# A change to a kernel

A Trainium2 kernel in Tile. Each change is traced through the code before it is run; then its result is given, and at the end why.

## The inputs

The reference program's inputs, by name, type and shape:

~~~text
x: float32 [1250, 512]
src: int32 [21250]
dst: int32 [21250]
edge_attr_64: float32 [21250, 64]
L0_gnn_Wq: float32 [512, 2048]
L0_gnn_bq: float32 [2048]
L0_gnn_Wk: float32 [512, 2048]
L0_gnn_bk: float32 [2048]
L0_gnn_Wv: float32 [512, 2048]
L0_gnn_bv: float32 [2048]
L0_gnn_Wskip: float32 [512, 2048]
L0_gnn_bskip: float32 [2048]
L0_gnn_Wlin: float32 [2048, 512]
L0_gnn_blin: float32 [512]
L0_gnn_gamma: float32 [512]
L0_gnn_beta: float32 [512]
L0_ffn_gate_w: float32 [4, 512]
L0_ffn_thr_w: float32 [1, 512]
L0_ffn_fc1_w: float32 [4, 512, 512]
L0_ffn_lora_A: float32 [4, 512, 16]
L0_ffn_lora_B: float32 [4, 16, 512]
L0_ffn_fc2_w: float32 [4, 512, 512]
L1_gnn_u: float32 [1, 16]
L1_gnn_W1: float32 [576, 1024]
L1_gnn_b1: float32 [1024]
L1_gnn_W2: float32 [1024, 512]
L1_gnn_b2: float32 [512]
L1_ffn_Wq: float32 [512, 512]
L1_ffn_bq: float32 [512]
L1_ffn_Wk: float32 [512, 512]
L1_ffn_bk: float32 [512]
L1_ffn_Wv: float32 [512, 512]
L1_ffn_bv: float32 [512]
L1_ffn_Wo: float32 [512, 512]
L1_ffn_bo: float32 [512]
L1_ffn_g1: float32 [512]
L1_ffn_beta1: float32 [512]
L1_ffn_g2: float32 [512]
L1_ffn_beta2: float32 [512]
L1_ffn_Wg: float32 [512, 8]
L1_ffn_bg: float32 [8]
L1_ffn_W1: float32 [8, 512, 256]
L1_ffn_b1: float32 [8, 256]
L1_ffn_W2: float32 [8, 256, 512]
L1_ffn_b2: float32 [8, 512]
~~~

## The kernel

This version passes the check below. Parts that the changes do not touch are left out, as marked.

~~~python
import math
from contextlib import ExitStack
import concourse.bass as bass
import concourse.tile as tile
from concourse import mybir
from concourse._compat import with_exitstack
from concourse.bass import ds
from concourse.masks import make_identity
F32 = mybir.dt.float32
F16 = mybir.dt.float16
I32 = mybir.dt.int32
AF = mybir.ActivationFunctionType
OP = mybir.AluOpType
AX = mybir.AxisListType
PSUM = bass.MemoryType.PSUM
DRAM = bass.MemoryType.DRAM
P = 128
N = 1250
D = 512
NB = 10
NP = NB * P
# ... lines 22 to 25 left out
WR = 16
NW = NP // WR
WC = 3
# ... lines 29 to 31 left out
NG = NW // 2
# ... lines 33 to 35 left out
BIG = 1e30
EPS = 1e-5
SA = 4.0
SW = 32.0
SP = 4096.0
# ... lines 41 to 46 left out
def body(ctx: ExitStack, tc: tile.TileContext, A, out, dbg=None):
# ... lines 48 to 51 left out
    dram = ctx.enter_context(tc.tile_pool(name="dram", bufs=1, space=DRAM))
    psum_es = ctx.enter_context(ExitStack())
    psum = psum_es.enter_context(tc.tile_pool(name="psum", bufs=2, space=PSUM))
    small = ctx.enter_context(tc.tile_pool(name="small", bufs=4))
    def bank(tag, name):
        return psum.tile([P, 512], F32, name=name, tag=tag, bufs=2)
    def split(hi, lo, src, scale):
        first = nc.scalar.activation(hi, src, AF.Copy, scale=float(scale))
        nc.vector.scalar_tensor_tensor(lo, src, float(scale), hi, op0=OP.mult, op1=OP.subtract)
        return first
# ... lines 62 to 68 left out
    def split_bias(hi, lo, src, bias):
        nc.scalar.activation(hi, src, AF.Identity, bias=bias)
        nc.vector.scalar_tensor_tensor(lo, src, bias, hi, op0=OP.add, op1=OP.subtract)
    def split_relu(hi, lo, src):
        nc.scalar.activation(hi, src, AF.Relu)
        nc.vector.scalar_tensor_tensor(lo, src, 0.0, hi, op0=OP.max, op1=OP.subtract)
    def mm3(ps, lh, ll, rh, rl, start, stop):
        nc.tensor.matmul(ps, lh, rh, start=start, stop=False)
        nc.tensor.matmul(ps, lh, rl, start=False, stop=False)
        nc.tensor.matmul(ps, ll, rh, start=False, stop=stop)
    minus_half = consts.tile([P, 1], F32)
    nc.vector.memset(minus_half, -0.5)
    def ln_stats(src, eps, tag, n=P):
        st = small.tile([P, 6], F32, name="st", tag=tag + "st")
        nc.vector.bn_stats(st[:n], src)
        mv = small.tile([P, 2], F32, name="mv", tag=tag + "mv")
        nc.vector.bn_aggr(mv[:n], st[:n])
        ve = small.tile([P, 1], F32, name="ve", tag=tag + "ve")
        nc.vector.tensor_scalar(ve[:n], mv[:n, 1:2], float(eps), None, op0=OP.add)
        rs = small.tile([P, 1], F32, name="rs", tag=tag + "rs")
        nc.gpsimd.tensor_tensor(rs[:n], ve[:n], minus_half[:n], op=OP.pow)
        return mv[:n, 0:1], rs[:n]
    def layernorm(dst, src, eps, tag, n=P):
        mu, rs = ln_stats(src, eps, tag, n)
        nc.vector.tensor_scalar(dst, src, mu, rs, op0=OP.subtract, op1=OP.mult)
    def norm_affine(dst, src, gamma, add, eps, tag, n=P, tmp=None):
        mu, rs = ln_stats(src, eps, tag, n)
        tmp = dst if tmp is None else tmp
        nc.vector.scalar_tensor_tensor(tmp, src, mu, gamma, op0=OP.subtract, op1=OP.mult)
        nc.vector.scalar_tensor_tensor(dst, tmp, rs, add, op0=OP.mult, op1=OP.add)
# ... lines 99 to 234 left out
    def fold(x, s, es):
# ... lines 236 to 239 left out
        tmp = wes.enter_context(tc.tile_pool(name="ftmp", bufs=1, side="right"))
        fes = wes.enter_context(ExitStack())
        one = fes.enter_context(tc.tile_pool(name="f1", bufs=1))
        two = fes.enter_context(tc.tile_pool(name="f2", bufs=2))
        man = wes.enter_context(ExitStack())
        man.enter_context(tc.manual_schedule())
        loaded, pieces = [], []
        live = Ctx()
        live.n = 0
# ... lines 249 to 258 left out
        def piece():
            assert not full()
            w, r, k, n, eye = loaded.pop(0)
            if w.t is None:
                w.t = spl.tile([P, 2, 4, D], F16, name="wspl", tag="spl")
                live.n += 1
            if eye:
                for q in range(n):
                    c = k + q
                    nc.vector.tensor_tensor(r[:, q, c * P:(c + 1) * P], r[:, q, c * P:(c + 1) * P], ident, op=OP.add)
            split(w.t[:, 0, k:k + n], w.t[:, 1, k:k + n], r[:, :n], SW)
            w.done = k + n
            ahead()
# ... lines 272 to 284 left out
        def columns():
# ... lines 286 to 291 left out
            bb = one.tile([P, 4, 4], F32, name="bb")
# ... lines 293 to 325 left out
        def norm_rows(b):
# ... lines 327 to 331 left out
            if b > 0:
                yr = two.tile([P, 2, D], F16, name="yr", bufs=3)
# ... lines 334 to 356 left out
        def alone(b):
# ... lines 358 to 362 left out
            nc.vector.scalar_tensor_tensor(ut, pr[:, :4], 1.0 / (SA * SW * math.sqrt(D)), x.cst, op0=OP.mult, op1=OP.add)
# ... lines 364 to 369 left out
        def rows(wl, h, brow):
            pb = bank("S", "pbr")
# ... lines 372 to 383 left out
        for k in range(4):
            for w, n in zip(qk[0], ("wqT", "wkT")):
                pieces.append((w, A[n], 0, k, 1, False))
# ... lines 387 to 396 left out
        next(ew)
# ... lines 398 to 401 left out
        def st():
            norm_stats(next(stats))
        def nr():
            norm_rows(next(norms))
        def ed():
            next(ew)
        def wi():
            next(wins)
# ... lines 410 to 413 left out
        for c, beside in enumerate(((st,), (ed, st), (columns,), (piece,))):
# ... lines 415 to 419 left out
        run(piece)
        for i in range(4):
            split(G[0][:, 0, i], G[0][:, 1, i], pgs[i], 1.0 / SW)
        vecs(*qk[0], 0)
        retire(*qk[0])
        beside = {1: ((piece, st), (piece, st), (piece, st), (piece, st), (st, st, st, norm_scales)),
                  2: ((wi, piece), (norm_shifts, piece, nr), (piece, nr, wi), (piece, nr), (nr, nr, ed)),
                  3: ((piece, nr), (piece, nr), (piece, nr), (piece, nr), (nr, nr, lora))}
        run(piece, piece, ed, wi, st)
# ... lines 429 to 453 left out
        split(cf[:, 0], cf[:, 1], pc[:64], 1.0 / SW)
# ... lines 455 to 460 left out
        nc.vector.tensor_scalar(brow, brow, SA * SW, None, op0=OP.mult)
        blocks = iter(range(NB))
        def more():
            if len(loaded) and not full():
                piece()
            b = next(blocks, None)
# ... lines 467 to 473 left out
        for q in range(4):
            s.tnext(q)
            piece()
        psk = [bank(t, "psk") for t in ("t", "t", "z", "z")]
        for h in range(4):
# ... lines 479 to 481 left out
            if h == 1:
                for g in range(2):
                    s.turn(g)
# ... lines 485 to 498 left out
        for i in range(4):
            split(x.sk[:, 0, i], x.sk[:, 1, i], psk[i], 1.0 / SW)
        split(x.brs[:, 0], x.brs[:, 1], brow, 1.0)
        wes.close()
    def counts(tmp, b, gsrc):
        cn = tmp.tile([P, 1], F32, name="cn")
        nc.vector.tensor_scalar(cn, gsrc[:, 2 * EA:], 1.0, None, op0=OP.max)
        nc.vector.reciprocal(cn, cn)
# ... lines 507 to 510 left out
        bb = slice(b * P, (b + 1) * P)
        nc.vector.tensor_tensor(gsrc[:, :EA], gsrc[:, :EA], gsrc[:, EA:2 * EA], op=OP.add)
        gh = tmp.tile([P, P], F16, name="gh")
        nc.scalar.activation(gh[:, :EA], gsrc[:, :EA], AF.Copy, scale=cn)
        nc.vector.scalar_tensor_tensor(gh[:, EA:], gsrc[:, :EA], cn, gh[:, :EA], op0=OP.mult, op1=OP.subtract)
        nc.sync.dma_start(ghd[bb, :], gh)
# ... lines 517 to 533 left out
    EPA = EPS * (SA * SW) ** 2
    def sparse(es, x):
# ... lines 536 to 539 left out
        U = one.tile([P, NG], F32, name="U")
# ... lines 541 to 545 left out
        TT = [one.tile([P, 2, 4, 8, WR, 4], F16, name="TT0")]
        xts = s.xts = [one.tile([P, 8, P], F16, name=f"xts{i}") for i in range(3)]
        XG = []
# ... lines 549 to 565 left out
        def load_u():
            uv = ud.rearrange("(g w d) h -> w (d h) g", w=2, d=WR)
            for w in range(2):
                nc.sync.dma_start(U[w * 64:w * 64 + 64], uv[w])
        def load_dst(b, slot=None):
# ... lines 571 to 579 left out
        def turn(g):
            nc.sync.dma_start_transpose(XT[g % 2].rearrange("p w c k e -> p (w c k) e"), XG[g % 4][:WP].rearrange("p w c n -> p (w c n)"))
        def tnext(q):
# ... lines 583 to 592 left out
            for m in range(4):
                h, j = divmod(4 * k + m, 4)
                src = ps[:, m * P:(m + 1) * P].rearrange("p (w d) -> p w d", d=WR)
                split_bias(t[:, 0, j, :, :, h], t[:, 1, j, :, :, h], src, TB[:, h, j:j + 1])
        def soft(g):
            t = TT[g // 4 % 2]
            ps = bank("S", "pS")
# ... lines 600 to 606 left out
            nc.vector.tensor_scalar(pe, DB[g % 2], rid[:, g:g + 1], -BIG, op0=OP.not_equal, op1=OP.mult)
            mx = small.tile([P, 1], F32, name="mx")
            nc.vector.tensor_tensor_reduce(pe, ps[:, :WE], pe, op0=OP.add, op1=OP.max, scale=1.0, scalar=-BIG, accum_out=mx)
            nm = small.tile([P, 1], F32, name="nm")
            nc.vector.tensor_scalar(nm, mx, -SC, 1e20, op0=OP.mult, op1=OP.min)
            eb = small.tile([P, 1], F32, name="eb")
            uu = U[:, g:g + 1]
            nc.vector.tensor_scalar(eb, nm, uu, uu, op0=OP.subtract, op1=OP.add)
            den = small.tile([P, 1], F32, name="den")
            nc.scalar.activation(pe, pe, AF.Exp, bias=eb, scale=SC, accum_out=den)
            rc = small.tile([P, 1], F32, name="rc")
            nc.vector.tensor_scalar(den, den, 1e-30, 1.0 / SP, op0=OP.max, op1=OP.mult)
            nc.vector.reciprocal(rc, den)
            p2 = ph
            pv = pe.rearrange("p (c e) -> p c e", c=WC)
            nc.scalar.activation(p2[:, 0, :, :WP], pv, AF.Copy, scale=rc)
            nc.vector.scalar_tensor_tensor(p2[:, 1, :, :WP], pv, rc, p2[:, 0, :, :WP], op0=OP.mult, op1=OP.subtract)
        def turn_p(g):
            nc.sync.dma_start_transpose(PTT[g % 2].rearrange("p a c n -> p (a c) n"), ph.rearrange("p a c n -> p (a c n)"))
        def loop():
            with ExitStack() as es:
                one = es.enter_context(tc.tile_pool(name="l1", bufs=1))
                two = es.enter_context(tc.tile_pool(name="l2", bufs=2))
                es.enter_context(tc.manual_schedule())
                XG.append(one.tile([P, 2, WC, 2 * D], F16, name="xg3"))
                TT.append(one.tile([P, 2, 4, 8, WR, 4], F16, name="TT1"))
# ... lines 633 to 635 left out
                def zgroup(g):
                    pt = PTT[g % 2]
                    ps = bank("z", "pz")
                    for c in range(WC):
                        for a, k in ((0, 0), (0, 1), (1, 0)):
                            for w in range(2):
                                ww = slice(w * 64, w * 64 + 64)
# ... lines 643 to 645 left out
                    split(ZR[g][:, 0], ZR[g][:, 1], ps, 1.0 / SP)
                def turn_z(g):
                    nc.sync.dma_start_transpose(ZT[g // 4 % 2][:, :, g % 4], ZR.pop(g).rearrange("p a n -> p (a n)"))
# ... lines 649 to 653 left out
                def outpart(b, h):
# ... lines 655 to 660 left out
                    if h == 3:
                        biases(ps, GT.pop(b), x.brs)
                        nc.gpsimd.tensor_tensor(FIN[b], FIN[b], bet, op=OP.add)
                def last(b):
                    ps, OUT[b] = PO.pop(b), FIN.pop(b)
                    norm_affine(OUT[b], ps, gam, OUT[b], EPA, "a", tmp=ps)
                def put(b):
                    nc.sync.dma_start(xad[b * P:(b + 1) * P, :], OUT.pop(b))
# ... lines 669 to 672 left out
                at = one.tile([P, AC, 2 * EA + 1], F16, name="at")
                nc.vector.memset(at[:, :, 2 * EA:], 1.0)
                WI, WA, RV, GT, OD = {}, {}, {}, {}, {}
                def attr_load(q):
# ... lines 677 to 680 left out
                    if k == 0:
                        RV[b] = nc.sync.value_load(x.sta[0:1, b:b + 1], min_val=0, max_val=E - w * P)
                        WI[b] = two.tile([P, AWIN[0]], I32, name="wi")
# ... lines 684 to 688 left out
                def attr_prep(q):
# ... lines 690 to 694 left out
                    if k == 0:
                        wf = two.tile([P, AWIN[0]], F32, name="wf")
                        nc.vector.tensor_scalar(wf[:, :w], WI[b][:, :w], float(-b * P), None, op0=OP.add)
                        WI[b] = wf
                    split(at[:, :n, :EA], at[:, :n, EA:2 * EA], WA[q][:, :n], SA)
# ... lines 700 to 702 left out
                def attrs(q):
# ... lines 704 to 707 left out
                    pg = bank("z", "pG")
                    for c in range(n):
                        nc.tensor.matmul(pg[:, :2 * EA + 1], OD[q][:, c], at[:, c], start=c == 0, stop=c == n - 1)
                    if k == 0:
                        GT[b] = one.tile([P, 2 * EA + 1], F32, name="gt")
                        nc.vector.tensor_copy(GT[b], pg[:, :2 * EA + 1])
                    else:
                        nc.vector.tensor_tensor(GT[b], GT[b], pg[:, :2 * EA + 1], op=OP.add)
# ... lines 716 to 721 left out
                for g in range(4 * NB + 6):
# ... lines 723 to 729 left out
                    if g + 2 < NG:
                        turn(g + 2)
# ... lines 732 to 742 left out
                    if k == 1 and 0 < b <= NB:
                        GT[b - 1] = turn_sel(two, GT[b - 1])
# ... lines 745 to 757 left out
        s.turn, s.tnext, s.soft, s.turn_p, s.loop = turn, tnext, soft, turn_p, loop
        return s
    def dense(x):
        with ExitStack() as es:
# ... lines 762 to 771 left out
            for b in range(NB):
# ... lines 773 to 775 left out
                def chunk(e0, k):
# ... lines 777 to 784 left out
                    split(at[:k, :EA], at[:k, EA:2 * EA], ca[:k], SA)
# ... lines 786 to 792 left out
                    for o, n in NSL:
                        ps = bank("S", "pF")
# ... lines 795 to 805 left out
                nc.vector.tensor_scalar(z, acc[:, :N], 0.0, -BIG, op0=OP.is_equal, op1=OP.mult)
                nc.scalar.activation(lt, acc[:, :N], AF.Ln, bias=tiny)
                nc.vector.scalar_tensor_tensor(lt, lt, 1.0 / SC, z, op0=OP.mult, op1=OP.add)
                nc.sync.dma_start(Ls[b * P:(b + 1) * P], lt)
                nc.sync.dma_start(Gs[b * P:(b + 1) * P], acc[:, N:])
        with ExitStack() as es:
            one = es.enter_context(tc.tile_pool(name="q1", bufs=1))
            two = es.enter_context(tc.tile_pool(name="q2", bufs=2))
            U = one.tile([P, NB, 4], F32, name="qU")
            nc.sync.dma_start(U, ud.rearrange("(b p) h -> p b h", p=P))
# ... lines 816 to 823 left out
            for h in range(4):
                for b in range(NB):
                    bb = slice(b * P, (b + 1) * P)
                    t = two.tile([P, 2, 4, P], F16, name="qT")
                    for j in range(4):
                        ps = bank("t", "qpT")
                        for c in range(4):
                            mm3(ps[:, :P], x.G[h][:, 0, c, j * P:(j + 1) * P], x.G[h][:, 1, c, j * P:(j + 1) * P],
                                xh[:, c, bb], xl[:, c, bb], c == 0, c == 3)
                        split_bias(t[:, 0, j], t[:, 1, j], ps[:, :P], x.TB[:, h, j:j + 1])
                    L = one.tile([P, N], F32, name="qL")
                    nc.sync.dma_start(L, Ls[bb])
                    m3 = small.tile([P, 3], F32, name="m3")
                    for k, (n0, n) in enumerate(NSL):
                        ps = bank("S", "qpS")
                        for j in range(4):
                            mm3(ps[:, :n], t[:, 0, j], t[:, 1, j], xh[:, j, n0:n0 + n], xl[:, j, n0:n0 + n], j == 0, j == 3)
                        nc.vector.tensor_tensor_reduce(L[:, n0:n0 + n], ps[:, :n], L[:, n0:n0 + n], op0=OP.add, op1=OP.max,
                                                       scale=1.0, scalar=-BIG, accum_out=m3[:, k:k + 1])
# ... lines 843 to 845 left out
                    nc.vector.tensor_scalar(nm, mx, -SC, 1e20, op0=OP.mult, op1=OP.min)
                    eb = small.tile([P, 1], F32, name="eb")
                    uu = U[:, b, h:h + 1]
                    nc.vector.tensor_scalar(eb, nm, uu, uu, op0=OP.subtract, op1=OP.add)
                    den = small.tile([P, 1], F32, name="den")
                    nc.scalar.activation(L, L, AF.Exp, bias=eb, scale=SC, accum_out=den)
                    rc = small.tile([P, 1], F32, name="rc")
                    nc.vector.tensor_scalar(den, den, 1e-30, 1.0 / SP, op0=OP.max, op1=OP.mult)
                    nc.vector.reciprocal(rc, den)
                    nc.scalar.activation(ph[:, 0, :N], L, AF.Copy, scale=rc)
                    nc.vector.scalar_tensor_tensor(ph[:, 1, :N], L, rc, ph[:, 0, :N], op0=OP.mult, op1=OP.subtract)
# ... lines 857 to 860 left out
                    for i in range(4):
                        xc = two.tile([P, NB, 2, P], F16, name="qxc")
# ... lines 863 to 868 left out
                        split(zt[:, 0, i], zt[:, 1, i], ps[:, :P], 1.0 / SP)
                    ps = bank("fo", "qpo")
                    for i in range(4):
                        if h == 0:
                            mm3(ps, xh[:, i, bb], xl[:, i, bb], x.sk[:, 0, i], x.sk[:, 1, i], i == 0, False)
                        mm3(ps, zt[:, 0, i], zt[:, 1, i], x.W[h][:, 0, i], x.W[h][:, 1, i], h > 0 and i == 0, i == 3 and h < 3)
                    acc = two.tile([P, D], F32, name="qacc")
                    if h > 0:
                        nc.sync.dma_start(acc, skd[bb, :])
                    if h == 3:
                        gt = two.tile([P, 2 * EA + 1], F32, name="qgt")
                        nc.sync.dma_start(gt, Gs[bb])
                        biases(ps, turn_sel(two, counts(two, b, gt)), x.brs)
                    if h == 0:
                        nc.scalar.activation(acc, ps, AF.Copy)
                    else:
                        nc.vector.tensor_tensor(acc, acc, ps, op=OP.add)
                    if h < 3:
                        nc.sync.dma_start(skd[bb, :], acc)
                    else:
                        xi = load_x(two, b, "qx")
                        nc.vector.tensor_tensor(xi, xi, bet, op=OP.add)
                        norm_affine(acc, acc, gam, xi, EPA, "a")
                        nc.sync.dma_start(xad[bb, :], acc)
# ... lines 893 to 896 left out
    late = ctx.enter_context(tc.tile_pool(name="late", bufs=1, side="right"))
# ... lines 898 to 900 left out
    yT = late.tile([P, 2, 4, NP], F16)
# ... lines 902 to 917 left out
    x4d = dram.tile([NP, D], F32, name="x4d")
    xcd = dram.tile([NP, D], F32, name="xcd")
    yd = dram.tile([NP, D], F32, name="yd")
    ymd = dram.tile([MT * P, D], F32, name="ymd")
    def load_w(pool, raws, name, src, nk, width, scale=SW, t=None, tag="rw"):
# ... lines 923 to 925 left out
        for k0 in range(0, nk, step):
# ... lines 927 to 930 left out
            if width > 512:
                for n0 in range(0, width, 512):
                    split(t[:, 0, k0, n0:n0 + 512], t[:, 1, k0, n0:n0 + 512], rr[:, 0, n0:n0 + 512], scale)
            else:
                w = 512 // width
                for k in range(k0, k1, w):
                    split(t[:, 0, k:k + w], t[:, 1, k:k + w], rr[:, k - k0:k - k0 + w], scale)
# ... lines 938 to 946 left out
    def rows2(pool, o, src, scale):
        q, n = o.shape[1], o.shape[2]
        r = pool.tile([q, n], F32, name="r2f", tag=f"r2f{q}_{n}")
        nc.sync.dma_start(r, src.rearrange("(q n) -> q n", n=n) if len(src.shape) == 1 else src)
        t = pool.tile([q, 2, n], F16, name="r2h", tag=f"r2h{q}_{n}")
        split(t[:, 0], t[:, 1], r, scale)
        for k in range(2):
            nc.sync.dma_start(o[k:k + 1], t[:, k])
    def norm_T(b, pool):
        y = pool.tile([P, D], F32, name="yn")
        layernorm(y, xs[:, b], EPS, "n")
        yr = pool.tile([P, 2, D], F16, name="yr")
        split(yr[:, 0], yr[:, 1], y, SA)
        nc.sync.dma_start_transpose(yT[:, :, :, b * P:(b + 1) * P].rearrange("p a k n -> p (a k) n"), yr.rearrange("p a n -> p (a n)"))
        return y
    def stage_b(es, raws, f1):
        one = es.enter_context(tc.tile_pool(name="b1", bufs=1))
        two = es.enter_context(tc.tile_pool(name="b2", bufs=2))
        sm = es.enter_context(tc.tile_pool(name="bsm", bufs=4))
# ... lines 966 to 968 left out
        split(gws[:, 0], gws[:, 1], gw, SW)
# ... lines 970 to 972 left out
        for e in range(4):
            split(las[:, e, :, 0], las[:, e, :, 1], la[:, e], SW)
        cf = one.tile([P, 2, D], F16, name="cf")
        nc.sync.dma_start(cf, cfd)
        norm_T(0, two)
        norm_T(1, two)
        for e in range(4):
            load_w(one, raws, "f1", A["fc1T"][e], 4, D, t=f1[e])
        def gate(b):
            bb = slice(b * P, (b + 1) * P)
            pg = bank("S", "pgt")
            for k in range(4):
                mm3(pg[:, :5], yT[:, 0, k, bb], yT[:, 1, k, bb], gws[:, 0, k], gws[:, 1, k], k == 0, k == 3)
            isc = 1.0 / (SA * SW)
            lg = sm.tile([P, 8], F32, name="lg")
            nc.vector.tensor_scalar(lg[:, :5], pg[:, :5], isc, None, op0=OP.mult)
            mx = sm.tile([P, 1], F32, name="gmx")
            nc.vector.tensor_reduce(mx, lg[:, :4], axis=AX.X, op=OP.max)
            nc.vector.tensor_scalar(lg[:, :4], lg[:, :4], mx, None, op0=OP.subtract)
            nc.vector.tensor_scalar(lg[:, 4:5], lg[:, 4:5], -1.0, 80.0, op0=OP.mult, op1=OP.min)
            ex = sm.tile([P, 8], F32, name="gex")
            nc.scalar.activation(ex[:, :5], lg[:, :5], AF.Exp)
            rr = sm.tile([P, 2], F32, name="grr")
            nc.vector.tensor_reduce(rr[:, 0:1], ex[:, :4], axis=AX.X, op=OP.add)
            nc.vector.tensor_scalar(rr[:, 1:2], ex[:, 4:5], 1.0, 4.0, op0=OP.add, op1=OP.mult)
            nc.vector.reciprocal(rr, rr)
            w = sm.tile([P, 4], F32, name="gw4")
            nc.vector.tensor_scalar(w, ex[:, :4], rr[:, 0:1], rr[:, 1:2], op0=OP.mult, op1=OP.subtract)
            nc.vector.tensor_scalar(w, w, 0.0, None, op0=OP.max)
            ws = sm.tile([P, 2], F32, name="gws2")
            nc.vector.tensor_reduce(ws[:, 0:1], w, axis=AX.X, op=OP.add)
            nc.vector.tensor_scalar(ws[:, 1:2], ws[:, 0:1], 0.0, None, op0=OP.is_equal)
            nc.vector.tensor_tensor(ws[:, 0:1], ws[:, 0:1], ws[:, 1:2], op=OP.add)
            nc.vector.reciprocal(ws[:, 0:1], ws[:, 0:1])
            nc.vector.tensor_scalar(w, w, ws[:, 0:1], 1.0 / (SA * SW * SW), op0=OP.mult, op1=OP.mult)
            return w
        for s in range(5):
            n0 = s * 256
            w2 = [gate(2 * s), gate(2 * s + 1)]
            for b in (2 * s + 2, 2 * s + 3):
                if b < NB:
                    norm_T(b, two)
            pls = [bank("z", "pl") for _ in range(2)]
            for e in range(4):
                hd = two.tile([P, 2, 4, 256], F16, name="hd")
                for m2 in range(2):
                    ps = bank("t", "ph")
                    for q in range(2):
                        m = 2 * m2 + q
                        for k in range(4):
                            mm3(ps[:, q * 256:(q + 1) * 256], f1[e][:, 0, k, m * P:(m + 1) * P], f1[e][:, 1, k, m * P:(m + 1) * P],
                                yT[:, 0, k, n0:n0 + 256], yT[:, 1, k, n0:n0 + 256], k == 0, k == 3)
                    split_relu(hd[:, 0, 2 * m2:2 * m2 + 2], hd[:, 1, 2 * m2:2 * m2 + 2], ps.rearrange("p (q n) -> p q n", q=2))
                for o in range(2):
                    oo = slice(o * P, (o + 1) * P)
# ... lines 1028 to 1033 left out
            for o in range(2):
                b = 2 * s + o
                pl = pls[o][:, :P].rearrange("p (e a r) -> p e a r", e=4, a=2)
                l1 = sm.tile([P, 4, 2, 16], F32, name="l1")
                nc.scalar.activation(l1, pl, AF.Copy)
                l2 = sm.tile([P, 4, 16], F32, name="l2")
                nc.vector.tensor_tensor(l2, l1[:, :, 0], l1[:, :, 1], op=OP.add)
                nc.vector.tensor_tensor(l2, l2, w2[o][:, :, None].to_broadcast([P, 4, 16]), op=OP.mult)
                l2f = l2.rearrange("p e r -> p (e r)")
                lh = sm.tile([P, P], F16, name="lh")
                split(lh[:, :64], lh[:, 64:], l2f, SA)
                pt = psum.tile([P, P], F16, name="ptl", tag="S")
                nc.tensor.transpose(pt, lh, ident)
                lT = sm.tile([P, P], F16, name="lT")
# ... lines 1048 to 1051 left out
                nc.vector.scalar_tensor_tensor(xs[:, b], po, 1.0 / (SA * SW), xs[:, b], op0=OP.mult, op1=OP.add)
    def stage_c(es, raws, b2):
        one = es.enter_context(tc.tile_pool(name="c1", bufs=1, side="right"))
        two = es.enter_context(tc.tile_pool(name="c2", bufs=2, side="right"))
# ... lines 1056 to 1067 left out
        nc.scalar.activation(wa, wr, AF.Copy, scale=SW)
        nc.vector.scalar_tensor_tensor(wbf[:EA], wr[:EA], SW, wa[:EA], op0=OP.mult, op1=OP.subtract)
        rows2(one, wb[EA:EA + 2], A["L1_gnn_b1"], SA * SW)
        w2 = load_w(one, raws, "w2", A["L1_gnn_W2"], 8, D)
        yield
        def prep(b):
            if b < NB:
                y = norm_T(b, two)
# ... lines 1076 to 1079 left out
        for s in range(5):
            n0 = s * 256
            prep(2 * s + 2)
            prep(2 * s + 3)
            h = two.tile([P, 2, 8, 256], F16, name="hc")
            for m2 in range(4):
                ps = bank("t", "phc")
                for q in range(2):
                    m = 2 * m2 + q
                    mm = slice(m * P, (m + 1) * P)
                    pq = ps[:, q * 256:(q + 1) * 256]
                    for k in range(4):
                        mm3(pq, w1[:, 0, k, mm], w1[:, 1, k, mm],
                            yT[:, 0, k, n0:n0 + 256], yT[:, 1, k, n0:n0 + 256], k == 0, False)
                    nc.tensor.matmul(pq, wa[:, mm], aggT[:, n0:n0 + 256], start=False, stop=False)
                    nc.tensor.matmul(pq, wb[:, m], agg2[:, n0:n0 + 256], start=False, stop=True)
                split_relu(h[:, 0, 2 * m2:2 * m2 + 2], h[:, 1, 2 * m2:2 * m2 + 2], ps.rearrange("p (q n) -> p q n", q=2))
            for o in range(2):
                b = 2 * s + o
                oo = slice(o * P, (o + 1) * P)
# ... lines 1100 to 1102 left out
                nc.vector.scalar_tensor_tensor(xs[:, b], po, 1.0 / (SA * SW * SW), xs[:, b], op0=OP.mult, op1=OP.add)
                nc.sync.dma_start(xcd[b * P:(b + 1) * P, :], xs[:, b])
                nc.sync.dma_start(yd[b * P:(b + 1) * P, :], norm_T(b, two))
    def attn_weights(pool, raws, ctxT):
        wv = load_w(None, raws, "Wv", A["L1_ffn_Wv"], 4, D, t=ctxT[:, :, :, :D])
        wqk = []
        for n in ("Wq", "Wk"):
            wqk.append(load_w(pool, raws, n, A["L1_ffn_" + n], 4, D))
        bv = pool.tile([2, 1, D], F16, name="bv")
        rows2(pool, bv, A["L1_ffn_bv"], SA * SW)
        rows2(pool, bo, A["L1_ffn_bo"], SA * SW)
        return wqk, wv, bv
    def attention(dl, weights, bqk, vhl, ctxT):
        wqk, wv, bv = weights
        with ExitStack() as es:
            qk = es.enter_context(tc.tile_pool(name="atqk", bufs=2, side="right"))
            big = es.enter_context(tc.tile_pool(name="atbig", bufs=5, side="right"))
            at = es.enter_context(tc.tile_pool(name="at1", bufs=1, side="right"))
            sm = es.enter_context(tc.tile_pool(name="dsm", bufs=4, side="right"))
            ps3 = es.enter_context(tc.tile_pool(name="psd", bufs=2, space=PSUM))
            es.enter_context(tc.manual_schedule())
            ph = [at.tile([P, 2, NP], F16, name=f"dph{i}") for i in range(4)]
            for t in ph:
                nc.gpsimd.memset(t[:, :, N:], 0.0)
            PTD = [[at.tile([P, 2, NB, 256], F16, name=f"ptd{e}{i}") for i in range(2)] for e in range(2)]
            KS = ((0, 512), (512, 512), (1024, N - 1024))
            HV = [slice(0, 64), slice(64, P)]
            scale = 0.125 / (SA * SW) ** 2
            units = [(hp, b) for hp in range(4) for b in range(NB)]
            NU = len(units)
            QN, KN, QS, KH, ST, PJ = {}, {}, {}, {}, {}, {}
            LG, PE, MN, DEN, RC, AV = {}, {}, {}, {}, {}, {}
            def piece(hp, v, s):
                if s == 0:
                    if v == 0:
                        QN[hp] = qk.tile([P, NP], F16, name="qn")
                        QS[hp] = qk.tile([P, 2, NP], F16, name="qs")
                        ST[hp, v] = qk.tile([P, NP], F16, name="ql", bufs=1)
                    else:
                        KN[hp] = qk.tile([P, NP], F16, name="kn")
                        KH[hp] = qk.tile([P, 2, NP], F16, name="kh2")
                        ST[hp, v] = qk.tile([P, NP], F16, name="kh", bufs=1)
                nn = slice(s * 256, s * 256 + 256)
                mm = slice(hp * P, (hp + 1) * P)
# ... lines 1147 to 1157 stand in the diff
                        for k in range(2):
                            if v == 0:
                                nc.sync.dma_start(QS[hp][HV[k], e], (QN[hp], st)[k][HV[e]])
                            else:
                                nc.sync.dma_start(KH[hp][HV[k], e], st[HV[e]])
            def value(b):
                bb = slice(b * P, (b + 1) * P)
                ps = AV[b] = ps3.tile([P, D], F32, name="pv", tag="m")
                for k in range(4):
                    mm3(ps, yT[:, 0, k, bb], yT[:, 1, k, bb], wv[:, 0, k], wv[:, 1, k], k == 0, False)
                nc.tensor.matmul(ps, ones2, bv[:, 0], start=False, stop=True)
            def value_split(b):
                split(vhl[:, b, :, 0], vhl[:, b, :, 1], AV.pop(b).rearrange("p (h d) -> p h d", h=8), 1.0 / SW)
            def logits(t, e):
                if t >= NU:
                    return
                hp, b = units[t]
                bb = slice(b * P, (b + 1) * P)
                ps = LG[t, e] = ps3.tile([P, 3 * D], F32, name="pS", tag="S")
                for n0, n in KS:
                    nc.tensor.matmul(ps[:, n0:n0 + n], QS[hp][:, e, bb], KH[hp][:, e, n0:n0 + n], start=True, stop=False)
                if e == 1:
                    for n0, n in KS:
                        for i in range(2):
                            nc.tensor.matmul(LG[t, i][:, n0:n0 + n], QN[hp][HV[i], bb], KN[hp][HV[i], n0:n0 + n], start=False, stop=True)
            def evac(t, e):
                if t >= NU:
                    return
                if e == 0:
                    MN[t] = sm.tile([P, 2], F32, name="dmn")
                pe = PE[t, e] = big.tile([P, N], F32, name="pe", tag="pe")
                nc.vector.tensor_scalar(pe, LG.pop((t, e))[:, :N], -scale, None, op0=OP.mult, op1=OP.min, accum_out=MN[t][:, e:e + 1])
            def expo(t, e):
                if t >= NU:
                    return
                if e == 0:
# ... lines 1194 to 1205 stand in the diff
                pe, p2 = PE[t, e], ph[t % 2 * 2 + e]
                nc.scalar.activation(p2[:, 0, :N] if direct(t, e) else pe, pe, AF.Copy, scale=RC[t][:, e:e + 1])
            def low(t, e):
                pe, p2 = PE.pop((t, e)), ph[t % 2 * 2 + e]
                if direct(t, e):
                    nc.vector.scalar_tensor_tensor(p2[:, 1, :N], pe, RC[t][:, e:e + 1], p2[:, 0, :N], op0=OP.mult, op1=OP.subtract)
                else:
                    nc.vector.tensor_copy(p2[:, 0, :N], pe)
                    nc.gpsimd.tensor_tensor(p2[:, 1, :N], pe, p2[:, 0, :N], op=OP.subtract)
            def turn(t, e):
                if t < 0:
                    return
                o = t % 2
                nc.sync.dma_start_transpose(PTD[e][t // 2 % 2][:, :, :, o * P:(o + 1) * P].rearrange("p a c n -> p (a c) n"),
                                            ph[t % 2 * 2 + e].rearrange("p a n -> p (a n)"))
            def av(p, half):
                if half == 0:
                    AV[p] = ps3.tile([P, D], F32, name="pav", tag="m")
                ps, hp = AV[p], p // 5
                for c in range(5 * half, 5 * half + 5):
                    n = rows_of(c)
                    for a, k in ((0, 0), (0, 1), (1, 0)):
# ... lines 1228 to 1246 stand in the diff
            vals = iter(range(4, NB))
            for e in range(2):
                logits(0, e)
            for e in range(2):
# ... lines 1251 to 1323 stand in the diff
        sm = es.enter_context(tc.tile_pool(name="aosm", bufs=4))
        wo = one.tile([P, 2, 4, D], F16, name="wo")
        for k in range(2):
# ... lines 1327 to 1347 stand in the diff
            pg = ps3.tile([P, D], F32, name="pgl", tag="m")
            for k in range(4):
                mm3(pg[:, :8], yT[:, 0, k, bb], yT[:, 1, k, bb], wgs[:, 0, k], wgs[:, 1, k], k == 0, k == 3)
            lg = sm.tile([P, 8], F32, name="mlg")
            nc.vector.scalar_tensor_tensor(lg, pg[:, :8], 1.0 / (SA * SW), bg, op0=OP.mult, op1=OP.add)
            m8 = sm.tile([P, 8], F32, name="m8")
            nc.vector.max(m8, lg)
            i8 = sm.tile([P, 8], mybir.dt.uint32, name="i8")
            nc.vector.max_index(i8, m8, lg)
# ... lines 1357 to 1363 stand in the diff
            w1 = wp.tile([P, 8, 2, 4, 256], F16, name="mw1")
            w2 = wp.tile([P, 8, 2, 2, D], F16, name="mw2")
            for e in range(8):
                nc.scalar.dma_start(w1[:, e].rearrange("p a k n -> p (a k n)"), m1d[e])
            for e in range(8):
                nc.scalar.dma_start(w2[:, e].rearrange("p a k n -> p (a k n)"), m2d[e])
            mo = es.enter_context(tc.tile_pool(name="mo1", bufs=1, reuse_waits="tile"))
            two = es.enter_context(tc.tile_pool(name="mo2", bufs=2, reuse_waits="tile"))
            pm = es.enter_context(tc.tile_pool(name="psm", bufs=2, space=PSUM))
            ones = mo.tile([P, P], F16, name="ones")
            nc.vector.memset(ones, 1.0)
            lower = mo.tile([P, P], F16, name="lower")
            nc.vector.memset(lower, -1.0)
            nc.gpsimd.affine_select(out=lower, in_=lower, pattern=[[-1, P]], compare_op=OP.is_ge, fill=0.0,
                                    base=0, channel_multiplier=1)
            ioi = mo.tile([P, 2, P], I32, name="ioi")
            nc.gpsimd.iota(ioi[:, 0], pattern=[[1, P]], base=0, channel_multiplier=0)
            nc.gpsimd.iota(ioi[:, 1], pattern=[[P, P]], base=0, channel_multiplier=1)
            io = mo.tile([P, P], F16, name="io")
            nc.vector.tensor_copy(io, ioi[:, 0])
            tof = mo.tile([P, MT], F32, name="tof")
            nc.vector.tensor_scalar(tof, ioi[:, 0, :MT], float(P), None, op0=OP.mult)
            tok = mo.tile([P, NB], F16, name="tok")
            nc.vector.memset(tok, 0.0)
            for b in range(NB):
                n = rows_of(b)
                nc.vector.tensor_copy(tok[:n, b:b + 1], ioi[:n, 1, b:b + 1])
            pR = pm.tile([P, D], F32, name="pR", tag="y")
            for b in range(NB):
                nc.tensor.matmul(pR[:, 8 * b:8 * NB + 8].rearrange("p (b e) -> p b e", e=8), ones,
# ... lines 1394 to 1404 left out
            nc.vector.tensor_scalar(off, sc[:, 3, 7:], float(P), None, op0=OP.mult)
            sm8 = mo.tile([P, NB, 8], F32, name="sm8")
            nc.vector.tensor_tensor(sm8, pR[:, :8 * NB].rearrange("p (b e) -> p b e", e=8), off[:, None, :8].to_broadcast([P, NB, 8]), op=OP.add)
            nc.vector.tensor_tensor(sm8, sm8, OH, op=OP.mult)
# ... lines 1409 to 1411 left out
            nc.vector.tensor_tensor(srel, slf[:, None, :].to_broadcast([P, MT, NB]), tof[:, :, None].to_broadcast([P, MT, NB]), op=OP.subtract)
            slot = mo.tile([P, NB], I32, name="slot")
# ... lines 1414 to 1423 left out
            rows2(mo, b2r, A["L1_ffn_b2"], SA * SW)
# ... lines 1425 to 1429 left out
            def fetch(t):
                pk = pm.tile([P, D], F32, name="pk", tag="k")
                oh = two.tile([P, NB, P], F16, name="oh")
# ... lines 1433 to 1435 left out
                ix = two.tile([P, 1], I32, name="ix", bufs=4)
                nc.vector.tensor_copy(ix, pk[:, 0:1])
                xg = two.tile([P, 2 * D], F16, name="xmg", bufs=3)
                nc.gpsimd.indirect_dma_start(out=xg, out_offset=None, in_=x4r[:, :],
                                             in_offset=bass.IndirectOffsetOnAxis(ap=ix, axis=0))
                XT[t] = two.tile([P, 8, P], F16, name="xmt", bufs=3)
                nc.sync.dma_start_transpose(XT[t], xg)
                ev = nc.vector.value_load(ei[0:1, t:t + 1], min_val=0, max_val=7)
                wt = two.tile([P, 2, 2048], F16, name="wmt")
# ... lines 1445 to 1447 left out
            def tile_(t):
# ... lines 1449 to 1454 left out
                hf = two.tile([P, 2, P], F32, name="hf")
                hh = two.tile([P, 2, 2, P], F16, name="hh")
                for m in range(2):
                    for k in range(4):
                        mm = slice(m * P, (m + 1) * P)
                        mm3(ps[:, m * P:(m + 1) * P], v1[:, 0, k, mm], v1[:, 1, k, mm], xt[:, k], xt[:, 4 + k], k == 0, k == 3)
                    nc.scalar.activation(hf[:, m], ps[:, m * P:(m + 1) * P], AF.Gelu, bias=b1[:, ds(ea, 1), m], scale=1.0 / (SA * SW))
                split(hh[:, 0], hh[:, 1], hf, SA)
# ... lines 1463 to 1466 left out
                y = two.tile([P, D], F32, name="ym")
                nc.scalar.activation(y, py, AF.Copy, scale=1.0 / (SA * SW))
# ... lines 1469 to 1477 left out
            nc.scalar.dma_start(x4, x4d.rearrange("(b p) n -> p b n", p=P))
            for b in range(NB):
                n = rows_of(b)
                yg = two.tile([P, D], F32, name="yg", bufs=4)
                nc.gpsimd.indirect_dma_start(out=yg[:n], out_offset=None, in_=ymd[:, :],
                                             in_offset=bass.IndirectOffsetOnAxis(ap=slot[:n, b:b + 1], axis=0))
                t = two.tile([P, D], F32, name="mt", bufs=4)
                nc.gpsimd.tensor_tensor(t[:n], yg[:n], x4[:n, b], op=OP.add)
                norm_affine(t[:n], t[:n], g2[:n], xs[:n, b], EPS, "n", n)
# ... lines 1487 to 1492 left out
    def advance(gen):
        next(gen, None)
# ... lines 1495 to 1500 left out
    split(wgs[:, 0], wgs[:, 1], wg, SW)
# ... lines 1502 to 1505 left out
    bqk = late.tile([P, 2, 4], F32)
    nc.sync.dma_start(bqk, A["bqkcols"])
    nc.scalar.activation(bqk, bqk, AF.Copy, scale=SA * SW)
# ... lines 1509 to 1524 left out
    vp = vs.enter_context(tc.tile_pool(name="dvhl", bufs=1))
    vhl = vp.tile([P, NB, 8, 2, 64], F16, name="vhl")
    ctxT = vp.tile([P, 2, 4, NP], F16, name="ctxT")
    dl = ExitStack()
    weights = attn_weights(dl.enter_context(tc.tile_pool(name="dwqk", bufs=1)), raws, ctxT)
# ... lines 1530 to 1539 left out
    attention(dl, weights, bqk, vhl, ctxT)
    vs.close()
    if "x4" in dbg:
        for b in range(NB):
            nc.sync.dma_start(dbg["x4"][b * P:(b + 1) * P], x4d[b * P:(b + 1) * P, :])
# ... lines 1545 to 1582 left out
~~~

## The check

Each version is built for the chip and then run in the instruction-level simulator with its race detector on. The run must end, and the outputs must be finite and agree with the reference within bounds. A version can fail by a data race, a semaphore race, a deadlock, NaN or inf, wrong values, a read of memory that it has not written, or a refusal by the build. The simulator fills memory that was never written with NaN and refuses most reads of bytes that still belong to an earlier tile. Tile gives a tile its slot at its first write; tiles of one tag take their slots in the order in which the code first writes them, while other ready work may be reordered; a deadlock over slots is found when the kernel is built.

## Change 1, to the kernel above

~~~diff
--- before.py
+++ after.py
@@ -1147,11 +1147,14 @@
                 ps = PJ[hp, v, s] = ps3.tile([P, D], F32, name="pq", tag="m")
                 for k in range(4):
                     mm3(ps[:, :256], wqk[v][:, 0, k, mm], wqk[v][:, 1, k, mm], yT[:, 0, k, nn], yT[:, 1, k, nn], k == 0, k == 3)
-            def piece_split(hp, v, s):
+            def piece_hi(hp, v, s):
                 nn = slice(s * 256, s * 256 + 256)
-                ps = PJ.pop((hp, v, s))
+                hi = QN[hp] if v == 0 else ST[hp, v]
+                nc.scalar.activation(hi[:, nn], PJ[hp, v, s][:, :256], AF.Identity, bias=bqk[:, v, hp:hp + 1])
+            def piece_lo(hp, v, s):
+                nn = slice(s * 256, s * 256 + 256)
                 hi, lo = (QN[hp], ST[hp, v]) if v == 0 else (ST[hp, v], KN[hp])
-                split_bias(hi[:, nn], lo[:, nn], ps[:, :256], bqk[:, v, hp:hp + 1])
+                nc.vector.scalar_tensor_tensor(lo[:, nn], PJ.pop((hp, v, s))[:, :256], bqk[:, v, hp:hp + 1], hi[:, nn], op0=OP.add, op1=OP.subtract)
                 if s == 4:
                     st = ST.pop((hp, v))
                     for e in range(2):
@@ -1194,12 +1197,14 @@
                     DEN[t] = sm.tile([P, 2], F32, name="dden")
                 pe = PE[t, e]
                 nc.scalar.activation(pe, pe, AF.Exp, bias=MN[t][:, e:e + 1], scale=-1.0, accum_out=DEN[t][:, e:e + 1])
-            def recip(t):
+            def recip(t, e):
                 if t >= NU:
                     return
-                RC[t] = sm.tile([P, 2], F32, name="drc")
-                nc.vector.tensor_scalar(DEN[t], DEN[t], 1.0 / SP, None, op0=OP.mult)
-                nc.vector.reciprocal(RC[t], DEN[t])
+                if e == 0:
+                    RC[t] = sm.tile([P, 2], F32, name="drc")
+                d, r = DEN[t][:, e:e + 1], RC[t][:, e:e + 1]
+                nc.vector.tensor_scalar(d, d, 1.0 / SP, None, op0=OP.mult)
+                nc.vector.reciprocal(r, d)
             def direct(t, e):
                 return t >= NU - 1 or (e == 0 and t % 2 == 0)
             def norm(t, e):
@@ -1228,19 +1233,23 @@
                         for e in range(2):
                             nc.tensor.matmul(ps[HV[e], :256], vhl[:n, c, 2 * hp + e, a], PTD[e][p % 2][:n, k, c],
                                              start=c == 0 and a == 0 and k == 0, stop=c == NB - 1 and a == 1)
-            def av_split(p):
+            def av_hi(p):
                 hp, n0 = p // 5, p % 5 * 256
-                split(ctxT[:, 0, hp, n0:n0 + 256], ctxT[:, 1, hp, n0:n0 + 256], AV.pop(p)[:, :256], 1.0 / SP)
-            for s in range(4):
-                for v in range(2):
-                    piece(0, v, s)
-                    piece_split(0, v, s)
+                nc.scalar.activation(ctxT[:, 0, hp, n0:n0 + 256], AV[p][:, :256], AF.Copy, scale=1.0 / SP)
+            def av_lo(p):
+                hp, n0 = p // 5, p % 5 * 256
+                nc.vector.scalar_tensor_tensor(ctxT[:, 1, hp, n0:n0 + 256], AV.pop(p)[:, :256], 1.0 / SP, ctxT[:, 0, hp, n0:n0 + 256],
+                                               op0=OP.mult, op1=OP.subtract)
+            def pieces_now(*qs):
+                for q in qs:
+                    piece(*q)
+                    piece_hi(*q)
+                    piece_lo(*q)
+            pieces_now(*[(0, v, s) for s in range(4) for v in range(2)])
             for b in range(2):
                 value(b)
                 value_split(b)
-            for v in range(2):
-                piece(0, v, 4)
-                piece_split(0, v, 4)
+            pieces_now(*[(0, v, 4) for v in range(2)])
             for b in range(2, 4):
                 value(b)
                 value_split(b)
@@ -1251,73 +1260,88 @@
                 evac(0, e)
                 expo(0, e)
                 logits(1, e)
-            recip(0)
+            for e in range(2):
+                recip(0, e)
             todo = iter([(hp, v, s) for hp in range(1, 4) for v in range(2) for s in range(5)])
             count = {3: 2, 4: 3, 5: 2, 6: 3}
             for u in (9, 19):
                 count.update({u: 1, u + 1: 1, u + 2: 1, u + 3: 2, u + 4: 1, u + 5: 2, u + 6: 1, u + 7: 1})
-            late_split = []
+            his, los = [], []
+            def split_hi():
+                while his:
+                    f, g, q = his.pop(0)
+                    f(*q)
+                    los.append((g, q))
+            def split_lo():
+                while los:
+                    g, q = los.pop(0)
+                    g(*q)
             fin = None
-            fins = []
-            def pieces():
-                n = count.get(t, 0)
-                if n:
-                    count[t] = n - 1
-                    if len(late_split) == 1:
-                        splits()
-                    q = next(todo)
-                    piece(*q)
-                    late_split.append(q)
-            def splits():
-                while late_split:
-                    piece_split(*late_split.pop(0))
+            plan = {}
+            for b in range(8):
+                t0 = 35 + b
+                for k, dt in (("mm", 0), ("u", 1), ("y", 2), ("gate", 4)):
+                    plan.setdefault(t0 + dt, []).append((k, b))
             for t in range(NU + 4):
                 odd = t % 2
                 p1, p2 = (t - 3) // 2, (t - 4) // 2
                 if t == 28:
-                    splits()
+                    split_hi()
+                    split_lo()
                     dl.close()
-                    fin, gate = attn_out(es, ctxT, ps3)
+                    fin = attn_out(es, ctxT, ps3)
                 if not odd and 0 <= p2 < 20:
                     av(p2, 1)
-                if odd:
-                    pieces()
+                    his.append((av_hi, av_lo, (p2,)))
                 if t < NU:
                     norm(t, 0)
                 evac(t + 1, 0)
                 expo(t + 1, 0)
+                split_lo()
                 logits(t + 2, 0)
+                if odd and count.get(t, 0):
+                    q = next(todo)
+                    piece(*q)
+                    his.append((piece_hi, piece_lo, q))
+                    count[t] -= 1
                 if t < NU:
                     norm(t, 1)
                 evac(t + 1, 1)
-                splits()
-                if not odd and 0 <= p2 < 20:
-                    av_split(p2)
-                    if p2 >= 15:
-                        fins += [2 * (p2 - 15), 2 * (p2 - 15) + 1]
+                recip(t + 1, 0)
                 expo(t + 1, 1)
+                split_hi()
                 logits(t + 2, 1)
-                turn(t - 1, 1) if t <= NU else None
+                if t <= NU:
+                    turn(t - 1, 1)
                 for e in range(2):
                     if t < NU:
                         low(t, e)
-                recip(t + 1)
+                recip(t + 1, 1)
                 if t < NU:
                     turn(t, 0)
+                for k, b in plan.get(t, ()):
+                    fin[k](b)
                 if odd and 0 <= p1 < 20:
                     av(p1, 0)
-                while count.get(t, 0):
-                    pieces()
+                for _ in range(count.get(t, 0)):
+                    q = next(todo)
+                    piece(*q)
+                    if _ < count[t] - 1:
+                        piece_hi(*q)
+                        piece_lo(*q)
+                    else:
+                        his.append((piece_hi, piece_lo, q))
                 if t < 3:
                     for b in (next(vals), next(vals)):
                         value(b)
                         value_split(b)
-                if fins and t >= 35:
-                    fin(fins.pop(0))
-            for b in fins:
-                fin(b)
-            for b in range(NB):
-                gate(b)
+            split_hi()
+            split_lo()
+            for b in (8, 9):
+                fin["mm"](b)
+            for k in ("u", "y", "gate"):
+                for b in (8, 9):
+                    fin[k](b)
     def attn_out(es, ctxT, ps3):
         two = es.enter_context(tc.tile_pool(name="ao2", bufs=2))
         one = es.enter_context(tc.tile_pool(name="ao1", bufs=1))
@@ -1327,21 +1351,29 @@
             nc.scalar.dma_start(wo[:, :, 2 * k:2 * k + 2].rearrange("p a k n -> p a (k n)"), wod[:, k])
         g1 = row_bcast(one, "g1", A["L1_ffn_g1"], D)
         be1 = row_bcast(one, "be1", A["L1_ffn_beta1"], D)
-        def fin(b):
+        U, PW = {}, {}
+        def fin_mm(b):
             bb = slice(b * P, (b + 1) * P)
-            u = two.tile([P, D], F32, name="u")
-            nc.sync.dma_start(u, yd[bb, :])
-            ps = ps3.tile([P, D], F32, name="pwo", tag="m")
+            U[b] = two.tile([P, D], F32, name="u")
+            nc.sync.dma_start(U[b], yd[bb, :])
+            ps = PW[b] = ps3.tile([P, D], F32, name="pwo", tag="m")
             for k in range(4):
                 mm3(ps, ctxT[:, 0, k, bb], ctxT[:, 1, k, bb], wo[:, 0, k], wo[:, 1, k], k == 0, False)
             nc.tensor.matmul(ps, ones2, bo[:, 0], start=False, stop=True)
-            nc.vector.scalar_tensor_tensor(u, ps, 1.0 / (SA * SW), u, op0=OP.mult, op1=OP.add)
-            norm_affine(u, u, g1, be1, EPS, "n")
-            nc.sync.dma_start(x4d[bb, :], u)
+        def fin_u(b):
+            u = U[b]
+            nc.vector.scalar_tensor_tensor(u, PW.pop(b), 1.0 / (SA * SW), u, op0=OP.mult, op1=OP.add)
+            U[b] = u, ln_stats(u, EPS, "n")
+        def fin_y(b):
+            bb = slice(b * P, (b + 1) * P)
+            u, (mu, rs) = U.pop(b)
+            nc.vector.scalar_tensor_tensor(u, u, mu, g1, op0=OP.subtract, op1=OP.mult)
+            nc.vector.scalar_tensor_tensor(u, u, rs, be1, op0=OP.mult, op1=OP.add)
             yr = two.tile([P, 2, D], F16, name="yr")
             split(yr[:, 0], yr[:, 1], u, SA)
+            nc.sync.dma_start_transpose(yT[:, :, :, bb].rearrange("p a k n -> p (a k) n"), yr.rearrange("p a n -> p (a n)"))
             nc.sync.dma_start(x4r[bb, :], yr.rearrange("p a n -> p (a n)"))
-            nc.sync.dma_start_transpose(yT[:, :, :, bb].rearrange("p a k n -> p (a k) n"), yr.rearrange("p a n -> p (a n)"))
+            nc.sync.dma_start(x4d[bb, :], u)
         def gate(b):
             bb = slice(b * P, (b + 1) * P)
             n = rows_of(b)
@@ -1357,7 +1389,7 @@
             i8f = sm.tile([P, 1], F32, name="i8f")
             nc.vector.tensor_copy(i8f, i8[:, 0:1])
             nc.vector.tensor_scalar(OH[:n, b], io8[:n], i8f[:n], None, op0=OP.is_equal)
-        return fin, gate
+        return {"mm": fin_mm, "u": fin_u, "y": fin_y, "gate": gate}
     def moe():
         with ExitStack() as es:
             wp = es.enter_context(tc.tile_pool(name="mow", bufs=1, side="right", reuse_waits="tile"))
~~~

### Trace

1. Hunks, in order.
 - `piece_split` becomes `piece_hi` (ACT into QN or ST) and `piece_lo` (DVE, pops PJ). Both read a PSUM tile of `ps3` tag "m".
 - `recip(t)` becomes `recip(t, e)`, one column of DEN and RC each.
 - `av_split` becomes `av_hi` (ACT) and `av_lo` (DVE, pops AV). `pieces_now` replaces the prologue loops.
 - The main loop gains queues `his` and `los`, a `plan` for the output steps, and a new order of pieces. It touches tag "m", `count` and `fin`.
 - `attn_out` is split into `fin_mm`, `fin_u`, `fin_y`, with dicts U and PW. The stores to yT, x4r and x4d change order.
 - The return value becomes a dict.

2. Which PSUM slots exist for tag "m"? `ps3` is `tc.tile_pool(name="psd", bufs=2, space=PSUM)`. Tag "S" tiles are [P, 3*D] F32 = 6144 bytes, three banks, two slots: six banks. Tag "m" is [P, D] F32 = 2048 bytes, one bank, two slots. That makes the eight banks of 2 KiB that the Trainium skill's PSUM page gives per partition. So at most two "m" tiles are live, and a third one's first matmul must wait for the last reader of one of them. Under the new split the last reader is the DVE half, `piece_lo` or `av_lo`.

3. Prologue. `pieces_now` issues piece, hi, lo for each q, then `value`/`value_split` pairs. Each tile is read out in the code before the next is opened. For v = 0, hi is QN[0] and lo is ST; for v = 1, hi is ST and lo is KN: the same assignment as the removed code. `s == 4` still pops ST after lo. This part closes.

4. Is `recip(t, e)` fed in time? `recip(t + 1, 0)` follows `expo(t + 1, 0)`, which wrote column 0 through `accum_out=DEN[t][:, e:e + 1]`. RC is created at e = 0. `recip(t + 1, 1)` follows `expo(t + 1, 1)`. The first reader, `norm(t, 0)`, comes in the next trip. Every column has its writer first.

5. Main loop, t = 0 to 2. `his` and `los` are empty: `count` has no key below 3, and p2 is negative. `value` tiles are opened and split at once. At the end of t = 2 no "m" tile is pending.

6. t = 3 (odd), count[3] = 2, p1 = 0, p2 = -1. `split_lo` is empty. The middle block runs `piece(A)`, appends A to `his`, and count[3] becomes 1. `split_hi` issues hi(A) and puts A in `los`. Then `av(0, 0)` opens AV[0]. Live: A, AV[0]; both slots are taken. The closing loop `for _ in range(count.get(t, 0))` runs once: `piece(B)`, a third tile. `_ < count[t] - 1` is 0 < 0, false, so B goes to `his`.

7. Does B alone lock? B's matmul waits for lo(A), issued at t = 4. Before it on DVE stand `low(3, e)`, `recip(4, 1)` and `evac(5, 0)`. The last reads `logits(5, 0)`, which PE received at t = 3 before B. Nothing on that path needs B, so by the engine queues B waits and then proceeds.

8. t = 4 (even), count[4] = 3, p2 = 0. `av(p2, 1)` finishes AV[0], and `his` is [B, AV0]. `split_lo` issues lo(A), which frees A's slot for B. The middle piece block is skipped, `odd` being 0. `split_hi` issues hi(B) and hi(AV0); `los` is now [B, AV0]. No other `split_lo` stands in the rest of this trip; the next call is at t = 5, after `expo(6, 0)`. So both "m" slots still belong to AV[0] and B, each with its DVE reader still to come.

9. The closing loop of t = 4 runs three times with count[4] = 3.
 - `_ = 0`: `piece(C)` needs a slot. It must wait for `av_lo(0)` or `piece_lo(B)`.
 - `0 < 2` is true, so `piece_hi(*q)` and `piece_lo(*q)` for C are issued straight away. `piece_lo(C)` reads `PJ.pop((hp, v, s))[:, :256]`, written by C's matmuls.
 - `piece_lo(B)` and `av_lo(0)` are issued only in t = 5, behind `piece_lo(C)` on the same DVE.

10. Can DVE reach lo(B) before lo(C)? The attention body enters `es.enter_context(tc.manual_schedule())`, under which the code's order is taken as each engine's order, and the Trainium skill's TensorE page calls DVE's queue strict FIFO. Then the cycle is complete: C's matmul waits for a slot, the slot waits for lo(B) or lo(AV0), those stand behind lo(C), and lo(C) waits for C's matmul. ACT shares it: hi(C) also stands blocked.

11. Could the removed code have met the same? Its `pieces()` carried `if len(late_split) == 1: splits()` before opening a new tile, and issued `av_split` in the same trip as `av(p2, 1)`. At t = 4 it had drained B and AV0 before opening C. That drain is gone, and no line replaces it ahead of the closing loop.

12. Remaining places: the plan. Keys are `t0 = 35 + b` plus 0, 1, 2, 4. NU = 4 * 10 = 40, so `range(NU + 4)` ends at t = 43. For b = 7: mm at 42, u at 43, y at 44, gate at 46. After the loop only 8 and 9 are handled. So `fin_y(7)` and gates 5, 6 and 7 are never issued; x4d and x4r rows 896 to 1023 and part of OH stay unwritten by these lines. `nc.scalar.dma_start(x4, x4d.rearrange(...))` reads those rows later. That is a second fault, but only a run that gets so far meets it.

13. ctxT for `fin_mm`: b = 2 at t = 37 needs p = 16, finished at t = 36, with `av_lo` at t = 37 before the plan loop. b = 6 at t = 41 needs p = 18, finished at 40 and split low at 41, also before. Blocks 8 and 9 follow the final `split_lo`. These orders hold.

14. "m" slots late on: at t = 37 `split_lo` frees AV[16], `fin_u(1)` pops PW[1], `fin_mm(2)` opens PW[2], then `av(17, 0)` opens: two live. No lock arises there, so the lock is confined to the piece loop.

15. Weighing. The cycle at t = 4 follows from two slots and fixed engine order, and slot deadlocks are found at build, before any unwritten row can be read. The dropped block 7 would be next, as an unwritten read. The remaining doubt is whether lo(B) could be moved ahead of lo(C) in spite of the manual schedule. The forecast is a deadlock.

Verdict before the run: it deadlocks (chance of passing: 2 in 100).

### Result

The version deadlocked.

~~~text
DeadlockException: Deadlock detected!
Tile pq_26430 (needed by I-26431, InstMatmult from kernel.py::76) is waiting for a slot of tag 'm' of pool 'psd' (bufs=2); all of that tag's slots are held by pav_26319, pq_26350.
If the tiles on a line above must be live at the same time, raise bufs= for their tag or give some of them another tag.
  line 1611, in kernel: with _tile.TileContext(nc) as tc:
~~~

## Trying a fix

Steps 8 to 10 found it: pav_26319 is AV[0], pq_26350 is B, pq_26430 is C. Both low halves must precede C. The plan has a like lock at t = 40, gate(1) ahead of fin_u(4), and drops step 12's calls; both are mended.

~~~diff
--- before.py
+++ after.py
@@ -1279,8 +1279,7 @@
             fin = None
             plan = {}
-            for b in range(8):
-                t0 = 35 + b
-                for k, dt in (("mm", 0), ("u", 1), ("y", 2), ("gate", 4)):
-                    plan.setdefault(t0 + dt, []).append((k, b))
+            for k, dt in (("u", 1), ("y", 2), ("gate", 4), ("mm", 0)):
+                for b in range(NB):
+                    plan.setdefault(35 + b + dt, []).append((k, b))
             for t in range(NU + 4):
                 odd = t % 2
@@ -1320,4 +1319,6 @@
                 if t < NU:
                     turn(t, 0)
+                if len(los) > 1:
+                    split_lo()
                 for k, b in plan.get(t, ()):
                     fin[k](b)
@@ -1338,8 +1339,6 @@
             split_hi()
             split_lo()
-            for b in (8, 9):
-                fin["mm"](b)
-            for k in ("u", "y", "gate"):
-                for b in (8, 9):
+            for t in range(NU + 4, 35 + NB + 4):
+                for k, b in plan.get(t, ()):
                     fin[k](b)
     def attn_out(es, ctxT, ps3):
~~~

At t = 4 lo(B) and lo(AV[0]) now precede C. At t = 40 fin_u(4) frees a bank before gate(1) opens pgl. In every trip fin_y(b) precedes fin_mm(b + 2), so two u tiles suffice. Trips 44 to 48 finish all ten blocks; block 8 starts at 43, after av_lo(19). The remaining risk is a race or another slot wait in lines the first deadlock kept from running. Chance of passing: 84 in 100.

The patched version passed the check.

The run confirms only that the three hunks together pass; none was tested alone, and the patched version was not run on a chip. The patch cures the fault. "Both low halves must precede C" is too strong: one freed slot is enough for C. The drain also fires at t = 5, 11, 13, 15, 21, 23 and 25, where no waiting tile could lock, and gives up the deferral there. A drain inside the closing loop would be narrower.

## Why change 1 failed

The deciding rule, two slots for tag "m" of `ps3`, comes from `bufs=2` in the code. Before the change, `splits()` and `av_split(p2)` read out both tiles in the trip that would open the next. The late tiles were covered too: `fin(b)` read its own tile at once, and every `gate` followed all the `fin` calls. With `pgl` kept in tag "m", overlapping them in `plan` needs at least one of the held tiles freed ahead of the `gate` that opens a third tile, as the pending `fin_u` does in the patch.

The trace in hindsight. The forecast and its cause were right; steps 8 to 10 decide it. Step 14 is false: "No lock arises there, so the lock is confined to the piece loop". At t = 40 the plan order is gate 1, y 3, u 4, mm 5, while AV[18], whose low half comes at t = 41, and PW[4] hold both slots, so `gate(1)` would lock too (no run met it alone). Step 15's "The dropped block 7 would be next" falls with it. Step 12 recounts correctly: `fin_y(7)` and gates 5 to 7 were missing; the patched version issues them in the trips of `range(NU + 4, 35 + NB + 4)`. The message settles step 15's doubt about moving lo(B) ahead; step 10 had taken the meaning of `manual_schedule` without a page.

To carry over. When a change under a manual schedule defers the reader that frees a tile's slot, list, for every trip that opens another tile of that tag, the tiles still held. If they fill the tag's slots, at least one of them must be freed by instructions that do not stand, on any engine, behind one that waits for the new tile. Do this for every opener of the tag, the late `gate` tiles included.
